# A change to a kernel

A Trainium2 kernel in raw Bass. Each change is traced through the code before it is run; then its result is given, and at the end why.

## The reference

~~~python
import numpy as np
import jax
import jax.numpy as jnp
def _softmax(x, axis=-1):
    return jax.nn.softmax(x, axis=axis)
def _gelu(x):
    return jax.nn.gelu(x, approximate=True)
def _silu(x):
    return jax.nn.silu(x)
def _sigmoid(x):
    return jax.nn.sigmoid(x)
def _layernorm(x, axis=-1, eps=1e-05):
    m = jnp.mean(x, axis=axis, keepdims=True)
    v = jnp.var(x, axis=axis, keepdims=True)
    return (x - m) / jnp.sqrt(v + eps)
def _scatter_add(tgt, idx, src, axis=0):
    return tgt.at[idx].add(src)
def _segment_sum(src, seg, n):
    return jax.ops.segment_sum(src, seg, n)
kernel_name = 'mk_adj_resnorm_d1_adj_r2_49085e'
def setup_inputs(seed: int=0):
    np.random.seed(seed)
    _w = jnp.asarray
    def _rec_inputs():
        import jax
        import jax.numpy as jnp
        _gk = jax.random.key(seed)
        x = -0.0006008 + 1.001 * jax.random.normal(jax.random.fold_in(_gk, 1), (8192, 128), jnp.float32)
        _a = jax.random.bernoulli(jax.random.fold_in(_gk, 2), 0.000976562, (8192, 8192))
        _a = jnp.logical_or(_a, jnp.eye(8192, dtype=bool))
        _af = _a.astype(jnp.float32)
        _af = _af * jax.random.uniform(jax.random.fold_in(_gk, 3), (8192, 8192), jnp.float32, 0.05, 1)
        adj = _af
        return (x, adj)
    x, adj = _rec_inputs()
    def _L0_gnn_setup():
        import jax, jax.numpy as jnp
        import numpy as np
        N = 5000
        F = 128
        key = jax.random.key(seed)
        k1, k2 = jax.random.split(key)
        x = jax.random.normal(k1, (N, F), dtype=jnp.float32)
        A = jax.random.uniform(k2, (N, N), dtype=jnp.float32)
        W = jnp.ones((F,), dtype=jnp.float32)
        return {'input': x, 'A': A, 'W': W}
    _L0_gnn_all = _L0_gnn_setup()
    _L0_gnn_in = {k: v for k, v in _L0_gnn_all.items() if k in ('W',)}
    del _L0_gnn_all
    return {'x': x, 'adj': adj, 'L0_gnn_W': _L0_gnn_in['W']}
def reference(x, adj, L0_gnn_W):
    import jax
    import jax.numpy as jnp
    def _L0_gnn_ref(input, A, W):
        import jax, jax.numpy as jnp
        import numpy as np
        N = 5000
        F = 128
        hidden = input * W
        return A @ hidden
    x = _layernorm(x + _L0_gnn_ref(x, adj, L0_gnn_W), axis=-1)
    return x
_drawn_inputs = setup_inputs
def setup_inputs(seed=0):
    import zlib
    import numpy as np
    out = dict(_drawn_inputs(seed))
    spreads = {'L0_gnn_W': (1.0, 0.2)}
    factors = {}
    for name, (base, spread) in spreads.items():
        noise = np.random.default_rng([zlib.crc32(name.encode()), seed]).standard_normal(out[name].shape)
        drawn = base * np.exp(spread * noise) if base else spread * noise
        out[name] = jnp.asarray(drawn.astype(out[name].dtype))
    for name, factor in factors.items():
        out[name] = (out[name] * factor).astype(out[name].dtype)
    return out
~~~

## The kernel

This version passes the check below.

~~~python
from contextlib import ExitStack
import concourse.bass as bass
from concourse import mybir
F32 = mybir.dt.float32
F32R = mybir.dt.float32r
ALU = mybir.AluOpType
ACT = mybir.ActivationFunctionType
P = 128
ROWS = 512
CHUNKS = 4
EPS = 1e-5
LINE = 2048
RAW = 6
HI = 3
LO = 3
XSEMS = 4
BANKS = 6
FIRST = 4
FINE = 3
APART = 12
LAST = 3
COPY_AFTER = 2
TURN_AFTER = 2
STATS_AFTER = 4
ROOT_AFTER = 6
NORM_AFTER = 7
STORE_AFTER = 16
def resnorm_program(nc, x, adj, w, ident, out):
    _, NC, F = x.shape
    TILES = adj.shape[0]
    TPG = NC // CHUNKS
    GROUPS = TILES // TPG
    BLOCKS = ROWS // P
    assert F == P and FINE <= min(FIRST, RAW) and GROUPS * ROWS == NC * P
    def tile_at(t):
        if t < FIRST * TPG:
            return t % FIRST, t // FIRST
        return t // TPG, t % TPG
    def last_tile(g):
        return FIRST * (TPG - 1) + g if g < FIRST else (g + 1) * TPG - 1
    def epilogue_from(g):
        if g == 0:
            return last_tile(FIRST - 1)
        return max(last_tile(g), epilogue_from(g - 1) + APART)
    def epilogue_of(t, after):
        return [g for g in range(GROUPS - 1) if epilogue_from(g) + after == t]
    def steps(t):
        if t < FINE:
            return [(slice(c, c + 1), t * CHUNKS + c + 1) for c in range(CHUNKS)]
        return [(slice(0, CHUNKS), made(t))]
    def made(t):
        return (t + 1) * CHUNKS if t < FINE else FINE * CHUNKS + t - FINE + 1
    WHOLE = [(g, 0, BLOCKS) for g in range(GROUPS - 1)]
    HALVES = [(GROUPS - 1, 0, BLOCKS // 2), (GROUPS - 1, BLOCKS // 2, BLOCKS)]
    def unit(g, b0):
        return g + (1 if b0 else 0)
    def last_bank(h):
        return (GROUPS + h) % BANKS
    with ExitStack() as ctx:
        def sb(name, shape, dt=F32, align=LINE):
            return ctx.enter_context(nc.sbuf_tensor(name, shape, dt, align_bytes=align))
        def sem(name):
            return ctx.enter_context(nc.semaphore(name))
        x_sb = sb("x_sb", [P, NC, F])
        x_hi = sb("x_hi", [P, NC, F], F32R)
        x_lo = sb("x_lo", [P, NC, F], F32R)
        raw = sb("raw", [P, RAW, CHUNKS, ROWS])
        a_hi = sb("a_hi", [P, HI, CHUNKS, ROWS], F32R)
        a_lo = sb("a_lo", [P, LO, CHUNKS, ROWS], F32R)
        yT = sb("yT", [P, ROWS])
        z = sb("z", [P, BLOCKS, F])
        o_sb = sb("o_sb", [P, BLOCKS, F])
        ident_sb = sb("ident_sb", [P, P])
        w_sb = sb("w_sb", [P, 1], align=32)
        stats = sb("stats", [P, BLOCKS, 6], align=32)
        moments = sb("moments", [P, BLOCKS, 2], align=32)
        neg_half = sb("neg_half", [P, BLOCKS], align=32)
        root = sb("root", [P, BLOCKS], align=32)
        rstd0 = sb("rstd0", [P, BLOCKS], align=32)
        newton = sb("newton", [P, BLOCKS], align=32)
        rstd = sb("rstd", [P, BLOCKS], align=32)
        eps = sb("eps", [P, 1], align=32)
        sums = ctx.enter_context(nc.psum_tensor("sums", [P, BANKS, ROWS], F32))
        turned = ctx.enter_context(nc.psum_tensor("turned", [P, BLOCKS, F], F32))
        consts_loaded = sem("consts_loaded")
        x_loaded = [sem(f"x_loaded{i}") for i in range(XSEMS)]
        first_loaded = [[sem(f"first_loaded{t}_{c}") for c in range(CHUNKS)] for t in range(FINE)]
        tile_loaded = [sem(f"tile_loaded{s}") for s in range(RAW)]
        x_hi_made = sem("x_hi_made")
        x_lo_made = sem("x_lo_made")
        hi_made = sem("hi_made")
        lo_made = sem("lo_made")
        tile_used = sem("tile_used")
        sums_copied = sem("sums_copied")
        sums_turned = sem("sums_turned")
        eps_made = sem("eps_made")
        half_summed = sem("half_summed")
        half_joined = sem("half_joined")
        z_made = sem("z_made")
        stats_made = sem("stats_made")
        moments_made = sem("moments_made")
        neg_half_made = sem("neg_half_made")
        root_made = sem("root_made")
        rstd0_made = sem("rstd0_made")
        newton_made = sem("newton_made")
        rstd_made = sem("rstd_made")
        rows_made = sem("rows_made")
        rows_stored = sem("rows_stored")
        CONSTS = 2 * 16
        def tile_landed(t):
            return 16 * (t // RAW + (0 if t % RAW < FINE else 1))
        block = ctx.enter_context(nc.Block())
        @block.sync
        def _(sp):
            def load_x(k):
                if k >= XSEMS:
                    sp.wait_ge(x_hi_made, k - XSEMS + 1)
                cs = slice(k * CHUNKS, (k + 1) * CHUNKS)
                sp.dma_start(x_sb[:, cs], x[:, cs]).then_inc(x_loaded[k % XSEMS], 16)
            def load(t):
                g, k = tile_at(t)
                if t >= RAW:
                    sp.wait_ge(lo_made, made(t - RAW))
                if t < FINE:
                    for c in range(CHUNKS):
                        sp.dma_start(raw[:, t, c], adj[g * TPG + k, :, c]).then_inc(first_loaded[t][c], 16)
                else:
                    sp.dma_start(raw[:, t % RAW], adj[g * TPG + k]).then_inc(tile_loaded[t % RAW], 16)
            def store(g, b0, b1):
                sp.wait_ge(rows_made, g * BLOCKS + b1)
                sp.dma_start(out[g, :, b0:b1], o_sb[:, b0:b1]).then_inc(rows_stored, 16)
            for t in range(TILES):
                g, k = tile_at(t)
                if g == 0:
                    load_x(k)
                load(t)
                if t == 2 * FIRST:
                    sp.dma_start(w_sb[:, :], w).then_inc(consts_loaded, 16)
                    sp.dma_start(ident_sb[:, :], ident).then_inc(consts_loaded, 16)
                for done in epilogue_of(t, STORE_AFTER):
                    store(*WHOLE[done])
            for done in range(GROUPS - 1):
                if epilogue_from(done) + STORE_AFTER >= TILES:
                    store(*WHOLE[done])
            for half in HALVES:
                store(*half)
            sp.wait_ge(rows_stored, 16 * (GROUPS + 1))
        @block.scalar
        def _(act):
            def split_x(k):
                cs = slice(k * CHUNKS, (k + 1) * CHUNKS)
                act.wait_ge(x_loaded[k % XSEMS], 16 * (k // XSEMS + 1))
                act.activation(x_hi[:, cs], x_sb[:, cs], ACT.Copy).then_inc(x_hi_made, 1)
            def split_tile(t):
                if t >= HI:
                    act.wait_ge(tile_used, t - HI + 1)
                for chunks, _ in steps(t):
                    if t < FINE:
                        act.wait_ge(first_loaded[t][chunks.start], 16)
                    else:
                        act.wait_ge(tile_loaded[t % RAW], tile_landed(t))
                    act.activation(a_hi[:, t % HI, chunks], raw[:, t % RAW, chunks], ACT.Copy)\
                       .then_inc(hi_made, 1)
            def copy_sums(g):
                act.wait_ge(tile_used, last_tile(g) + 1 if g < GROUPS - 1 else TILES - LAST)
                if g:
                    act.wait_ge(sums_turned, g)
                else:
                    act.wait_ge(consts_loaded, CONSTS)
                act.activation(yT[:, :], sums[:, g % BANKS], ACT.Copy, scale=w_sb[:, 0:1])\
                   .then_inc(sums_copied, 1)
            def take_root(g, b0, b1):
                act.wait_ge(moments_made, g * BLOCKS + b1)
                if g and b0 == 0:
                    act.wait_ge(rstd_made, g)
                act.activation(root[:, b0:b1], moments[:, b0:b1, 1], ACT.Sqrt, bias=eps[:, 0:1])\
                   .then_inc(root_made, 1)
            act.wait_ge(eps_made, 1)
            act.activation(root[0:1, 0:1], nc.const_aps.tensor(1.0, (1, 1), F32), ACT.Sqrt)
            for t in range(TILES):
                g, k = tile_at(t)
                if g == 0:
                    split_x(k)
                split_tile(t)
                for done in epilogue_of(t, COPY_AFTER):
                    copy_sums(done)
                for done in epilogue_of(t, ROOT_AFTER):
                    take_root(*WHOLE[done])
            copy_sums(GROUPS - 1)
            for half in HALVES:
                take_root(*half)
        @block.gpsimd
        def _(pool):
            for k in range(TPG):
                cs = slice(k * CHUNKS, (k + 1) * CHUNKS)
                pool.wait_ge(x_hi_made, k + 1)
                pool.tensor_tensor(x_lo[:, cs], x_sb[:, cs], x_hi[:, cs].bitcast(F32),
                                   ALU.subtract).then_inc(x_lo_made, 1)
        @block.vector
        def _(vec):
            def split_tile(t):
                if t >= LO:
                    vec.wait_ge(tile_used, t - LO + 1)
                for chunks, count in steps(t):
                    vec.wait_ge(hi_made, count)
                    vec.tensor_tensor(a_lo[:, t % LO, chunks], raw[:, t % RAW, chunks],
                                      a_hi[:, t % HI, chunks].bitcast(F32), ALU.subtract).then_inc(lo_made, 1)
            def join(g, b0, b1):
                h = unit(0, b0)
                vec.wait_ge(half_summed, h + 1)
                vec.wait_ge(sums_copied, GROUPS)
                vec.scalar_tensor_tensor(out=yT[:, b0 * P:b1 * P], in0=sums[:, last_bank(h), b0 * P:b1 * P],
                                         scalar=w_sb[:, 0:1], in1=yT[:, b0 * P:b1 * P],
                                         op0=ALU.mult, op1=ALU.add).then_inc(half_joined, 1)
            def residual(g, b0, b1):
                vec.wait_ge(sums_turned, unit(g, b0) + 1)
                vec.tensor_tensor(z[:, b0:b1], turned[:, b0:b1], x_sb[:, g * BLOCKS + b0:g * BLOCKS + b1],
                                  ALU.add).then_inc(z_made, 1)
                vec.wait_ge(z_made, unit(g, b0) + 1)
            def statistics(b0, b1):
                for b in range(b0, b1):
                    vec.bn_stats(stats[:, b], z[:, b]).then_inc(stats_made, 1)
            def variance(g, b0, b1):
                for b in range(b0, b1):
                    vec.wait_ge(stats_made, g * BLOCKS + b + 1)
                    vec.bn_aggr(moments[:, b], stats[:, b]).then_inc(moments_made, 1)
                vec.wait_ge(moments_made, g * BLOCKS + b1)
                vec.tensor_scalar(neg_half[:, b0:b1], moments[:, b0:b1, 1], -0.5, -0.5 * EPS,
                                  ALU.mult, ALU.add).then_inc(neg_half_made, 1)
            def refine(g, b0, b1):
                u = unit(g, b0)
                vec.wait_ge(root_made, u + 1)
                vec.reciprocal(rstd0[:, b0:b1], root[:, b0:b1]).then_inc(rstd0_made, 1)
                vec.wait_ge(rstd0_made, u + 1)
                vec.wait_ge(neg_half_made, u + 1)
                vec.tensor_tensor(newton[:, b0:b1], neg_half[:, b0:b1], rstd0[:, b0:b1], ALU.mult)\
                   .then_inc(newton_made, 1)
                vec.wait_ge(newton_made, 2 * u + 1)
                vec.tensor_tensor(newton[:, b0:b1], newton[:, b0:b1], rstd0[:, b0:b1], ALU.mult)\
                   .then_inc(newton_made, 1)
                vec.wait_ge(newton_made, 2 * u + 2)
                vec.scalar_tensor_tensor(out=rstd[:, b0:b1], in0=newton[:, b0:b1], scalar=1.5,
                                         in1=rstd0[:, b0:b1], op0=ALU.add, op1=ALU.mult)\
                   .then_inc(rstd_made, 1)
            def rows(g, b0, b1):
                vec.wait_ge(rstd_made, unit(g, b0) + 1)
                if g:
                    vec.wait_ge(rows_stored, 16 * g)
                for b in range(b0, b1):
                    vec.tensor_scalar(o_sb[:, b], z[:, b], moments[:, b, 0:1], rstd[:, b:b + 1],
                                      ALU.subtract, ALU.mult).then_inc(rows_made, 1)
            vec.memset(eps[:, :], EPS).then_inc(eps_made, 1)
            for t in range(TILES):
                split_tile(t)
                for done in epilogue_of(t, STATS_AFTER):
                    residual(*WHOLE[done])
                    statistics(0, BLOCKS // 2)
                for done in epilogue_of(t, STATS_AFTER + 1):
                    statistics(BLOCKS // 2, BLOCKS)
                    variance(*WHOLE[done])
                for done in epilogue_of(t, NORM_AFTER):
                    refine(*WHOLE[done])
                for done in epilogue_of(t, NORM_AFTER + 1):
                    rows(*WHOLE[done])
            first, second = HALVES
            join(*first)
            residual(*first)
            statistics(*first[1:])
            variance(*first)
            refine(*first)
            rows(*first)
            join(*second)
            residual(*second)
            statistics(*second[1:])
            variance(*second)
            refine(*second)
            rows(*second)
        @block.tensor
        def _(pe):
            def products(t):
                g, k = tile_at(t)
                bank = g % BANKS
                final = last_tile(g) if g < GROUPS - 1 else TILES - LAST - 1
                if g == 0:
                    pe.wait_ge(x_hi_made, k + 1)
                if k == 0 and g >= BANKS:
                    pe.wait_ge(sums_copied, g - BANKS + 1)
                def high(chunks):
                    for c in range(chunks.start, chunks.stop):
                        pe.matmul(sums[:, bank], x_hi[:, k * CHUNKS + c], a_hi[:, t % HI, c],
                                  start=(k == 0 and c == 0), stop=False)
                def low(chunks):
                    for c in range(chunks.start, chunks.stop):
                        mm = pe.matmul(sums[:, bank], x_hi[:, k * CHUNKS + c], a_lo[:, t % LO, c],
                                       start=False, stop=(t == final and c == CHUNKS - 1))
                    return mm
                def rest_of_x():
                    if g == 0:
                        pe.wait_ge(x_lo_made, k + 1)
                    for c in range(CHUNKS):
                        mm = pe.matmul(sums[:, bank], x_lo[:, k * CHUNKS + c], a_hi[:, t % HI, c],
                                       start=False, stop=False)
                    return mm
                if t < FINE:
                    for chunks, count in steps(t):
                        pe.wait_ge(hi_made, count)
                        high(chunks)
                        pe.wait_ge(lo_made, count)
                        low(chunks)
                    mm = rest_of_x()
                else:
                    pe.wait_ge(hi_made, made(t))
                    high(slice(0, CHUNKS))
                    rest_of_x()
                    pe.wait_ge(lo_made, made(t))
                    mm = low(slice(0, CHUNKS))
                mm.then_inc(tile_used, 1)
            def last_products(t, b0, b1, between=None):
                _, k = tile_at(t)
                rows = slice(b0 * P, b1 * P)
                bank = last_bank(unit(0, b0))
                pe.wait_ge(hi_made, made(t))
                for c in range(CHUNKS):
                    pe.matmul(sums[:, bank, rows], x_hi[:, k * CHUNKS + c], a_hi[:, t % HI, c, rows],
                              start=(t == TILES - LAST and c == 0), stop=False)
                for c in range(CHUNKS):
                    pe.matmul(sums[:, bank, rows], x_lo[:, k * CHUNKS + c], a_hi[:, t % HI, c, rows],
                              start=False, stop=False)
                if between:
                    turn(*between)
                pe.wait_ge(lo_made, made(t))
                for c in range(CHUNKS):
                    mm = pe.matmul(sums[:, bank, rows], x_hi[:, k * CHUNKS + c], a_lo[:, t % LO, c, rows],
                                   start=False, stop=(t == TILES - 1 and c == CHUNKS - 1))
                return mm
            def turn(g, b0, b1):
                if g < GROUPS - 1:
                    pe.wait_ge(sums_copied, g + 1)
                else:
                    pe.wait_ge(half_joined, unit(0, b0) + 1)
                if g == 0:
                    pe.wait_ge(consts_loaded, CONSTS)
                elif b0 == 0:
                    pe.wait_ge(z_made, g)
                for b in range(b0, b1):
                    mm = pe.transpose(turned[:, b], yT[:, b * P:(b + 1) * P], ident_sb[:, :])
                mm.then_inc(sums_turned, 1)
            for t in range(TILES - LAST):
                products(t)
                for done in epilogue_of(t, TURN_AFTER):
                    turn(*WHOLE[done])
            first, second = HALVES
            for t in range(TILES - LAST, TILES):
                mm = last_products(t, *first[1:])
            mm.then_inc(half_summed, 1)
            for t in range(TILES - LAST, TILES):
                mm = last_products(t, *second[1:], between=first if t == TILES - LAST else None)
            mm.then_inc(half_summed, 1)
            turn(*second)
def kernel(x, adj, L0_gnn_W):
    import numpy as np
    import concourse.bacc as bacc
    from concourse.bass_utils import run_bass_kernel_spmd
    n, f = x.shape
    groups, chunks = n // ROWS, n // P
    arrays = {
        "x_l": np.ascontiguousarray(np.asarray(x).reshape(chunks, P, f).transpose(1, 0, 2)),
        "adj_l": np.ascontiguousarray(
            np.asarray(adj).reshape(groups, ROWS, chunks // CHUNKS, CHUNKS, P).transpose(0, 2, 4, 3, 1)
        ).reshape(groups * chunks // CHUNKS, P, CHUNKS, ROWS),
        "w_l": np.asarray(L0_gnn_W).reshape(f, 1),
        "ident_l": np.eye(P, dtype=np.float32),
    }
    nc = bacc.Bacc("TRN2", target_bir_lowering=False, num_devices=1)
    aps = [nc.dram_tensor(name, a.shape, F32, kind="ExternalInput").ap() for name, a in arrays.items()]
    out = nc.dram_tensor("out_l", [groups, P, ROWS // P, f], F32, kind="ExternalOutput").ap()
    resnorm_program(nc, *aps, out)
    r = run_bass_kernel_spmd(nc, [arrays], core_ids=[0])
    return r.results[0]["out_l"].transpose(0, 2, 1, 3).reshape(n, f)
~~~

## The check

Each version is built for the chip and then run in the instruction-level simulator with its race detector on. The run must end, and the outputs must be finite and agree with the reference within bounds. A version can fail by a data race, a semaphore race, a deadlock, NaN or inf, wrong values, a read of memory that it has not written, or a refusal by the build. The simulator fills memory that was never written with NaN and refuses most reads of bytes that still belong to an earlier tile.

## Change 1, to the kernel above

~~~diff
--- before.py
+++ after.py
@@ -14,10 +14,12 @@
 HI = 3
 LO = 3
 XSEMS = 4
-BANKS = 6
-FIRST = 4
-FINE = 3
-APART = 12
+BANKS = 7
+FIRST = 6
+FINE = 4
+HALVED = 8
+APART = 10
+WARM = (9, 3, 5)
 LAST = 3
 COPY_AFTER = 2
 TURN_AFTER = 2
@@ -25,17 +27,18 @@
 ROOT_AFTER = 6
 NORM_AFTER = 7
 STORE_AFTER = 16
-def resnorm_program(nc, x, adj, w, ident, out):
-    _, NC, F = x.shape
-    TILES = adj.shape[0]
-    TPG = NC // CHUNKS
+def tile_at(t, tpg):
+    if t < FIRST * tpg:
+        return t % FIRST, t // FIRST
+    return t // tpg, t % tpg
+def resnorm_program(nc, x, head, adj, w, ident, out):
+    _, TPG, F = x.shape
+    F //= CHUNKS
+    TILES = FINE + adj.shape[0]
     GROUPS = TILES // TPG
     BLOCKS = ROWS // P
-    assert F == P and FINE <= min(FIRST, RAW) and GROUPS * ROWS == NC * P
-    def tile_at(t):
-        if t < FIRST * TPG:
-            return t % FIRST, t // FIRST
-        return t // TPG, t % TPG
+    assert F == P and GROUPS == TPG and CHUNKS * F == ROWS
+    assert FINE <= min(FIRST, RAW) and FINE + HALVED == 2 * RAW and FIRST < BANKS
     def last_tile(g):
         return FIRST * (TPG - 1) + g if g < FIRST else (g + 1) * TPG - 1
     def epilogue_from(g):
@@ -44,12 +47,12 @@
         return max(last_tile(g), epilogue_from(g - 1) + APART)
     def epilogue_of(t, after):
         return [g for g in range(GROUPS - 1) if epilogue_from(g) + after == t]
-    def steps(t):
-        if t < FINE:
-            return [(slice(c, c + 1), t * CHUNKS + c + 1) for c in range(CHUNKS)]
-        return [(slice(0, CHUNKS), made(t))]
-    def made(t):
-        return (t + 1) * CHUNKS if t < FINE else FINE * CHUNKS + t - FINE + 1
+    def pieces(t):
+        n = CHUNKS if t < FINE else 2 if t < FINE + HALVED else 1
+        return [slice(i * CHUNKS // n, (i + 1) * CHUNKS // n) for i in range(n)]
+    def made(t, i=None):
+        before = sum(len(pieces(u)) for u in range(min(t, FINE + HALVED))) + max(t - FINE - HALVED, 0)
+        return before + (len(pieces(t)) if i is None else i + 1)
     WHOLE = [(g, 0, BLOCKS) for g in range(GROUPS - 1)]
     HALVES = [(GROUPS - 1, 0, BLOCKS // 2), (GROUPS - 1, BLOCKS // 2, BLOCKS)]
     def unit(g, b0):
@@ -61,14 +64,14 @@
             return ctx.enter_context(nc.sbuf_tensor(name, shape, dt, align_bytes=align))
         def sem(name):
             return ctx.enter_context(nc.semaphore(name))
-        x_sb = sb("x_sb", [P, NC, F])
-        x_hi = sb("x_hi", [P, NC, F], F32R)
-        x_lo = sb("x_lo", [P, NC, F], F32R)
+        x_sb = sb("x_sb", [P, TPG, CHUNKS * F])
+        x_hi = sb("x_hi", [P, TPG, CHUNKS * F], F32R)
+        x_lo = sb("x_lo", [P, TPG, CHUNKS * F], F32R)
         raw = sb("raw", [P, RAW, CHUNKS, ROWS])
         a_hi = sb("a_hi", [P, HI, CHUNKS, ROWS], F32R)
         a_lo = sb("a_lo", [P, LO, CHUNKS, ROWS], F32R)
         yT = sb("yT", [P, ROWS])
-        z = sb("z", [P, BLOCKS, F])
+        z = sb("z", [P, BLOCKS * F])
         o_sb = sb("o_sb", [P, BLOCKS, F])
         ident_sb = sb("ident_sb", [P, P])
         w_sb = sb("w_sb", [P, 1], align=32)
@@ -81,11 +84,14 @@
         rstd = sb("rstd", [P, BLOCKS], align=32)
         eps = sb("eps", [P, 1], align=32)
         sums = ctx.enter_context(nc.psum_tensor("sums", [P, BANKS, ROWS], F32))
-        turned = ctx.enter_context(nc.psum_tensor("turned", [P, BLOCKS, F], F32))
+        turned = ctx.enter_context(nc.psum_tensor("turned", [P, BLOCKS * F], F32))
         consts_loaded = sem("consts_loaded")
         x_loaded = [sem(f"x_loaded{i}") for i in range(XSEMS)]
         first_loaded = [[sem(f"first_loaded{t}_{c}") for c in range(CHUNKS)] for t in range(FINE)]
+        half_loaded = [[sem(f"half_loaded{s}_{h}") for h in range(2)] for s in range(RAW)]
         tile_loaded = [sem(f"tile_loaded{s}") for s in range(RAW)]
+        first_x_loaded = sem("first_x_loaded")
+        zeros_made = sem("zeros_made")
         x_hi_made = sem("x_hi_made")
         x_lo_made = sem("x_lo_made")
         hi_made = sem("hi_made")
@@ -107,30 +113,43 @@
         rows_made = sem("rows_made")
         rows_stored = sem("rows_stored")
         CONSTS = 2 * 16
-        def tile_landed(t):
-            return 16 * (t // RAW + (0 if t % RAW < FINE else 1))
+        def piece_landed(t, i):
+            if t < FINE:
+                return first_loaded[t][i], 16
+            if t < FINE + HALVED:
+                return half_loaded[t % RAW][i], 16 * (1 if t < FINE + RAW else 2)
+            return tile_loaded[t % RAW], 16 * (t // RAW - 1)
+        def hi_of(t, chunks):
+            if t < TILES - 2:
+                return a_hi[:, t % HI, chunks]
+            return (x_lo if t == TILES - 1 else x_hi)[:, 0:CHUNKS][:, chunks]
+        def lo_of(t, chunks):
+            if t < TILES - 1:
+                return a_lo[:, t % LO, chunks]
+            return x_lo[:, CHUNKS:2 * CHUNKS][:, chunks]
         block = ctx.enter_context(nc.Block())
         @block.sync
         def _(sp):
             def load_x(k):
                 if k >= XSEMS:
-                    sp.wait_ge(x_hi_made, k - XSEMS + 1)
-                cs = slice(k * CHUNKS, (k + 1) * CHUNKS)
-                sp.dma_start(x_sb[:, cs], x[:, cs]).then_inc(x_loaded[k % XSEMS], 16)
+                    sp.wait_ge(x_hi_made, k - XSEMS + 2)
+                fs = slice(F if k == 0 else 0, CHUNKS * F)
+                sp.dma_start(x_sb[:, k, fs], x[:, k, fs]).then_inc(x_loaded[k % XSEMS], 16)
             def load(t):
-                g, k = tile_at(t)
                 if t >= RAW:
                     sp.wait_ge(lo_made, made(t - RAW))
-                if t < FINE:
-                    for c in range(CHUNKS):
-                        sp.dma_start(raw[:, t, c], adj[g * TPG + k, :, c]).then_inc(first_loaded[t][c], 16)
-                else:
-                    sp.dma_start(raw[:, t % RAW], adj[g * TPG + k]).then_inc(tile_loaded[t % RAW], 16)
+                for i, cs in enumerate(pieces(t)):
+                    landed, _ = piece_landed(t, i)
+                    if t >= FINE:
+                        sp.dma_start(raw[:, t % RAW, cs], adj[t - FINE, :, cs]).then_inc(landed, 16)
+                    elif (t, i) != (0, 0):
+                        sp.dma_start(raw[:, t, i], head[t, i]).then_inc(landed, 16)
             def store(g, b0, b1):
                 sp.wait_ge(rows_made, g * BLOCKS + b1)
                 sp.dma_start(out[g, :, b0:b1], o_sb[:, b0:b1]).then_inc(rows_stored, 16)
+            sp.dma_start(x_sb[:, 0, 0:F], x[:, 0, 0:F]).then_inc(first_x_loaded, 16)
             for t in range(TILES):
-                g, k = tile_at(t)
+                g, k = tile_at(t, TPG)
                 if g == 0:
                     load_x(k)
                 load(t)
@@ -148,19 +167,20 @@
         @block.scalar
         def _(act):
             def split_x(k):
-                cs = slice(k * CHUNKS, (k + 1) * CHUNKS)
+                fs = slice(F if k == 0 else 0, CHUNKS * F)
                 act.wait_ge(x_loaded[k % XSEMS], 16 * (k // XSEMS + 1))
-                act.activation(x_hi[:, cs], x_sb[:, cs], ACT.Copy).then_inc(x_hi_made, 1)
+                act.activation(x_hi[:, k, fs], x_sb[:, k, fs], ACT.Copy).then_inc(x_hi_made, 1)
             def split_tile(t):
-                if t >= HI:
+                if t >= TILES - 2:
+                    act.wait_ge(tile_used, (GROUPS - 1) * TPG + 2 * CHUNKS)
+                elif t >= HI:
                     act.wait_ge(tile_used, t - HI + 1)
-                for chunks, _ in steps(t):
-                    if t < FINE:
-                        act.wait_ge(first_loaded[t][chunks.start], 16)
-                    else:
-                        act.wait_ge(tile_loaded[t % RAW], tile_landed(t))
-                    act.activation(a_hi[:, t % HI, chunks], raw[:, t % RAW, chunks], ACT.Copy)\
-                       .then_inc(hi_made, 1)
+                for i, cs in enumerate(pieces(t)):
+                    landed, count = piece_landed(t, i)
+                    act.wait_ge(landed, count)
+                    act.activation(hi_of(t, cs), raw[:, t % RAW, cs], ACT.Copy).then_inc(hi_made, 1)
+                    if (t, i) == (0, 0):
+                        split_x(0)
             def copy_sums(g):
                 act.wait_ge(tile_used, last_tile(g) + 1 if g < GROUPS - 1 else TILES - LAST)
                 if g:
@@ -177,9 +197,11 @@
                    .then_inc(root_made, 1)
             act.wait_ge(eps_made, 1)
             act.activation(root[0:1, 0:1], nc.const_aps.tensor(1.0, (1, 1), F32), ACT.Sqrt)
+            act.wait_ge(first_x_loaded, 16)
+            act.activation(x_hi[:, 0, 0:F], x_sb[:, 0, 0:F], ACT.Copy).then_inc(x_hi_made, 1)
             for t in range(TILES):
-                g, k = tile_at(t)
-                if g == 0:
+                g, k = tile_at(t, TPG)
+                if g == 0 and k > 0:
                     split_x(k)
                 split_tile(t)
                 for done in epilogue_of(t, COPY_AFTER):
@@ -192,19 +214,19 @@
         @block.gpsimd
         def _(pool):
             for k in range(TPG):
-                cs = slice(k * CHUNKS, (k + 1) * CHUNKS)
-                pool.wait_ge(x_hi_made, k + 1)
-                pool.tensor_tensor(x_lo[:, cs], x_sb[:, cs], x_hi[:, cs].bitcast(F32),
-                                   ALU.subtract).then_inc(x_lo_made, 1)
+                pool.wait_ge(x_hi_made, k + 2)
+                if k == TPG - 1:
+                    pool.wait_ge(tile_used, 1)
+                pool.tensor_tensor(x_lo[:, k], x_sb[:, k], x_hi[:, k].bitcast(F32), ALU.subtract).then_inc(x_lo_made, 1)
         @block.vector
         def _(vec):
             def split_tile(t):
-                if t >= LO:
+                if LO <= t < TILES - 1:
                     vec.wait_ge(tile_used, t - LO + 1)
-                for chunks, count in steps(t):
-                    vec.wait_ge(hi_made, count)
-                    vec.tensor_tensor(a_lo[:, t % LO, chunks], raw[:, t % RAW, chunks],
-                                      a_hi[:, t % HI, chunks].bitcast(F32), ALU.subtract).then_inc(lo_made, 1)
+                for i, cs in enumerate(pieces(t)):
+                    vec.wait_ge(hi_made, made(t, i))
+                    vec.tensor_tensor(lo_of(t, cs), raw[:, t % RAW, cs],
+                                      hi_of(t, cs).bitcast(F32), ALU.subtract).then_inc(lo_made, 1)
             def join(g, b0, b1):
                 h = unit(0, b0)
                 vec.wait_ge(half_summed, h + 1)
@@ -214,12 +236,12 @@
                                          op0=ALU.mult, op1=ALU.add).then_inc(half_joined, 1)
             def residual(g, b0, b1):
                 vec.wait_ge(sums_turned, unit(g, b0) + 1)
-                vec.tensor_tensor(z[:, b0:b1], turned[:, b0:b1], x_sb[:, g * BLOCKS + b0:g * BLOCKS + b1],
+                vec.tensor_tensor(z[:, b0 * F:b1 * F], turned[:, b0 * F:b1 * F], x_sb[:, g, b0 * F:b1 * F],
                                   ALU.add).then_inc(z_made, 1)
                 vec.wait_ge(z_made, unit(g, b0) + 1)
             def statistics(b0, b1):
                 for b in range(b0, b1):
-                    vec.bn_stats(stats[:, b], z[:, b]).then_inc(stats_made, 1)
+                    vec.bn_stats(stats[:, b], z[:, b * F:(b + 1) * F]).then_inc(stats_made, 1)
             def variance(g, b0, b1):
                 for b in range(b0, b1):
                     vec.wait_ge(stats_made, g * BLOCKS + b + 1)
@@ -247,8 +269,9 @@
                 if g:
                     vec.wait_ge(rows_stored, 16 * g)
                 for b in range(b0, b1):
-                    vec.tensor_scalar(o_sb[:, b], z[:, b], moments[:, b, 0:1], rstd[:, b:b + 1],
+                    vec.tensor_scalar(o_sb[:, b], z[:, b * F:(b + 1) * F], moments[:, b, 0:1], rstd[:, b:b + 1],
                                       ALU.subtract, ALU.mult).then_inc(rows_made, 1)
+            vec.memset(x_lo[:, TPG - 1].bitcast(F32), 0.0).then_inc(zeros_made, 1)
             vec.memset(eps[:, :], EPS).then_inc(eps_made, 1)
             for t in range(TILES):
                 split_tile(t)
@@ -277,60 +300,69 @@
             rows(*second)
         @block.tensor
         def _(pe):
+            def zeros(n):
+                for _ in range(n):
+                    pe.matmul(sums[:, BANKS - 1], x_lo[:, TPG - 1, 0:P], x_lo[:, TPG - 1], start=True, stop=True)
             def products(t):
-                g, k = tile_at(t)
+                g, k = tile_at(t, TPG)
                 bank = g % BANKS
                 final = last_tile(g) if g < GROUPS - 1 else TILES - LAST - 1
-                if g == 0:
-                    pe.wait_ge(x_hi_made, k + 1)
+                if g == 0 and k > 0:
+                    pe.wait_ge(x_hi_made, k + 2)
                 if k == 0 and g >= BANKS:
                     pe.wait_ge(sums_copied, g - BANKS + 1)
                 def high(chunks):
                     for c in range(chunks.start, chunks.stop):
-                        pe.matmul(sums[:, bank], x_hi[:, k * CHUNKS + c], a_hi[:, t % HI, c],
+                        pe.matmul(sums[:, bank], x_hi[:, k, c * F:(c + 1) * F], hi_of(t, c),
                                   start=(k == 0 and c == 0), stop=False)
                 def low(chunks):
                     for c in range(chunks.start, chunks.stop):
-                        mm = pe.matmul(sums[:, bank], x_hi[:, k * CHUNKS + c], a_lo[:, t % LO, c],
+                        mm = pe.matmul(sums[:, bank], x_hi[:, k, c * F:(c + 1) * F], lo_of(t, c),
                                        start=False, stop=(t == final and c == CHUNKS - 1))
                     return mm
                 def rest_of_x():
                     if g == 0:
                         pe.wait_ge(x_lo_made, k + 1)
                     for c in range(CHUNKS):
-                        mm = pe.matmul(sums[:, bank], x_lo[:, k * CHUNKS + c], a_hi[:, t % HI, c],
+                        mm = pe.matmul(sums[:, bank], x_lo[:, k, c * F:(c + 1) * F], hi_of(t, c),
                                        start=False, stop=False)
                     return mm
                 if t < FINE:
-                    for chunks, count in steps(t):
-                        pe.wait_ge(hi_made, count)
-                        high(chunks)
-                        pe.wait_ge(lo_made, count)
-                        low(chunks)
+                    for i, cs in enumerate(pieces(t)):
+                        if t == 0 and i < len(WARM):
+                            zeros(WARM[i])
+                        if t == 0 and i < 2:
+                            pe.wait_ge(x_hi_made, i + 1)
+                        pe.wait_ge(hi_made, made(t, i))
+                        high(cs)
+                        pe.wait_ge(lo_made, made(t, i))
+                        low(cs)
                     mm = rest_of_x()
                 else:
-                    pe.wait_ge(hi_made, made(t))
-                    high(slice(0, CHUNKS))
+                    for i, cs in enumerate(pieces(t)):
+                        pe.wait_ge(hi_made, made(t, i))
+                        high(cs)
                     rest_of_x()
-                    pe.wait_ge(lo_made, made(t))
-                    mm = low(slice(0, CHUNKS))
+                    for i, cs in enumerate(pieces(t)):
+                        pe.wait_ge(lo_made, made(t, i))
+                        mm = low(cs)
                 mm.then_inc(tile_used, 1)
             def last_products(t, b0, b1, between=None):
-                _, k = tile_at(t)
+                _, k = tile_at(t, TPG)
                 rows = slice(b0 * P, b1 * P)
                 bank = last_bank(unit(0, b0))
                 pe.wait_ge(hi_made, made(t))
                 for c in range(CHUNKS):
-                    pe.matmul(sums[:, bank, rows], x_hi[:, k * CHUNKS + c], a_hi[:, t % HI, c, rows],
+                    pe.matmul(sums[:, bank, rows], x_hi[:, k, c * F:(c + 1) * F], hi_of(t, c)[:, rows],
                               start=(t == TILES - LAST and c == 0), stop=False)
                 for c in range(CHUNKS):
-                    pe.matmul(sums[:, bank, rows], x_lo[:, k * CHUNKS + c], a_hi[:, t % HI, c, rows],
+                    pe.matmul(sums[:, bank, rows], x_lo[:, k, c * F:(c + 1) * F], hi_of(t, c)[:, rows],
                               start=False, stop=False)
                 if between:
                     turn(*between)
                 pe.wait_ge(lo_made, made(t))
                 for c in range(CHUNKS):
-                    mm = pe.matmul(sums[:, bank, rows], x_hi[:, k * CHUNKS + c], a_lo[:, t % LO, c, rows],
+                    mm = pe.matmul(sums[:, bank, rows], x_hi[:, k, c * F:(c + 1) * F], lo_of(t, c)[:, rows],
                                    start=False, stop=(t == TILES - 1 and c == CHUNKS - 1))
                 return mm
             def turn(g, b0, b1):
@@ -343,8 +375,9 @@
                 elif b0 == 0:
                     pe.wait_ge(z_made, g)
                 for b in range(b0, b1):
-                    mm = pe.transpose(turned[:, b], yT[:, b * P:(b + 1) * P], ident_sb[:, :])
+                    mm = pe.transpose(turned[:, b * F:(b + 1) * F], yT[:, b * P:(b + 1) * P], ident_sb[:, :])
                 mm.then_inc(sums_turned, 1)
+            pe.wait_ge(zeros_made, 1)
             for t in range(TILES - LAST):
                 products(t)
                 for done in epilogue_of(t, TURN_AFTER):
@@ -363,11 +396,14 @@
     from concourse.bass_utils import run_bass_kernel_spmd
     n, f = x.shape
     groups, chunks = n // ROWS, n // P
+    tiles = chunks // CHUNKS
+    adj_t = np.asarray(adj).reshape(groups, ROWS, tiles, CHUNKS, P).transpose(0, 2, 4, 3, 1)
+    order = [tile_at(t, tiles) for t in range(groups * tiles)]
     arrays = {
-        "x_l": np.ascontiguousarray(np.asarray(x).reshape(chunks, P, f).transpose(1, 0, 2)),
-        "adj_l": np.ascontiguousarray(
-            np.asarray(adj).reshape(groups, ROWS, chunks // CHUNKS, CHUNKS, P).transpose(0, 2, 4, 3, 1)
-        ).reshape(groups * chunks // CHUNKS, P, CHUNKS, ROWS),
+        "x_l": np.ascontiguousarray(np.asarray(x).reshape(chunks, P, f).transpose(1, 0, 2))
+               .reshape(P, tiles, CHUNKS * f),
+        "head_l": np.stack([adj_t[g, k].transpose(1, 0, 2) for g, k in order[:FINE]]),
+        "adj_l": np.stack([adj_t[g, k] for g, k in order[FINE:]]),
         "w_l": np.asarray(L0_gnn_W).reshape(f, 1),
         "ident_l": np.eye(P, dtype=np.float32),
     }
~~~

### Trace

1. Hunks in order.
   - Constants: `BANKS` 7, `FIRST` 6, `FINE` 4, `HALVED` 8, `APART` 10, `WARM`.
   - `tile_at` moves to module level. `head` becomes an input and `TILES = FINE + adj.shape[0]`.
   - `steps` is replaced by `pieces` and `made(t, i)`.
   - `x_sb`, `x_hi`, `x_lo`, `z` and `turned` are reshaped at equal size.
   - New semaphores: `half_loaded`, `first_x_loaded`, `zeros_made`. New helpers: `piece_landed`, `hi_of`, `lo_of`.
   - Sync: x tile 0 loads in two parts, and adjacency loads go by piece.
   - Scalar: x tile 0 is split in two parts; the last two tiles go to `x_hi`/`x_lo`.
   - GpSimd: waits are `k + 2`, plus `tile_used` for the last k.
   - Vector: memset of `x_lo[:, TPG - 1]`, and new operands.
   - Tensor: `zeros` warm-up matmuls into bank 6, and piecewise products.
   - Host: `head_l` and a reordered `adj_l`.

2. Sizes. NC = 64, TPG = 16, GROUPS = 16, TILES = 4 + 252 = 256, F = 512 // 4 = 128. `x_sb` was 64*128 elements and is now 16*512, the same 32 KiB. SBUF does not grow. PSUM holds 7 banks of sums plus one of `turned`, which is 8 of 8. It fits. Semaphores come to about 61.

3. Host order. `order[:4]` is (0,0), (1,0), (2,0), (3,0), and `adj[t - FINE]` begins at tile 4. `head[t, i]` is [P, 512] after the `transpose(1, 0, 2)` of [P, CHUNKS, ROWS]. That matches `raw[:, t, i]`. The inputs reach `resnorm_program` in dictionary order x, head, adj, w, ident, as its signature names them.

4. Piece counts. `made(0, 0)` = 1, `made(3)` = 16, `made(4)` = 18, `made(11)` = 32, `made(12)` = 33. Landing counts: tiles 4 to 9 use slots 4,5,0,1,2,3 of `half_loaded` with 16; tiles 10 and 11 use slots 4 and 5 with 32; tile 12 uses `tile_loaded[0]` with 16*(2-1) = 16; tile 16 uses slot 4 with 16; tile 18 uses slot 0 with 32. Each count equals the loads made on that semaphore, if each load is issued. Reuse of a slot waits on `lo_made` of the tile six earlier, which itself followed the landing, so two loads do not share a semaphore in flight.

5. Is every piece actually loaded? In `load(t)` at t = 0, `pieces(0)` gives i = 0..3. The branch `if t >= FINE` is false. The next is `elif (t, i) != (0, 0):`. For i = 1, 2, 3 the DMAs `raw[:, 0, i] <- head[0, i]` are issued with their increments. For i = 0 the condition is false and nothing is issued. The special case implies that another place must issue `head[0, 0]`.

6. Search for that other place. Sync's only new line ahead of the loop is `sp.dma_start(x_sb[:, 0, 0:F], x[:, 0, 0:F]).then_inc(first_x_loaded, 16)`, which loads x. The scalar block starts with `act.wait_ge(eps_made, 1)`, the Sqrt activation, `act.wait_ge(first_x_loaded, 16)` and a Copy; it has no DMA. `split_x`, `split_tile`, `copy_sums` and `take_root` have none either. GpSimd's whole loop is two kinds of wait and a `tensor_tensor`. Vector adds a memset. Tensor adds matmuls. The unchanged lines between hunks come from the earlier code, where only sync issues DMAs and only `load` increments `first_loaded`. No instruction loads `head[0, 0]` into `raw[:, 0, 0]` or increments `first_loaded[0][0]`.

7. Who waits on it? Scalar at t = 0, i = 0: `landed, count = piece_landed(t, i)` returns `first_loaded[0][0], 16`, then `act.wait_ge(landed, count)`. The value stays 0. Scalar never issues the first `hi_of(0, ...)` activation, and `split_x(0)` after it is never reached, so `hi_made` stays 0 and `x_hi_made` stays 1.

8. The stop spreads. Vector runs the memsets of `x_lo` and `eps` and then waits at `vec.wait_ge(hi_made, made(t, i))` with 1. Tensor waits for `zeros_made`, issues `zeros(9)`, passes `x_hi_made >= 1`, and waits for `hi_made >= 1`. GpSimd waits for `x_hi_made >= 2`. Sync loads x tiles 0 to 3 as t = 0, 6, 12, 18 would bring them, but at t = 6 `sp.wait_ge(lo_made, made(t - RAW))` needs 4 and has 0. All five engines are stopped. No reader ever touches `raw[:, 0, 0]`, so this is not an unwritten read.

9. Does anything fail before that? The warm-up matmuls read `x_lo[:, TPG - 1]`, which the Vector memset wrote as F32 zeros through a bitcast, ordered by `pe.wait_ge(zeros_made, 1)`. Shapes are [P, 128] and [P, 512], one bank. Whether the builder objects to F32R operands written under F32 is something the Trainium skill does not say. GpSimd's later write of `x_lo[:, 15]` waits for `tile_used >= 1`, after the zeros. Bank 6 is next used by group 6 at t = 96 with start true, in tensor program order; the skill's TensorE page states that matmuls complete in program order.

10. Remaining x counts. `load_x(4)` waits for `x_hi_made >= 2`, met when tile 0's second part is split, so `x_loaded[0]` is reused safely. Products of group 0 with k > 0 wait for `k + 2`; t = 0 waits for 1 and then 2 over its first pieces. These close.

11. Reuse at the end. Tiles 254 and 255 put high parts in `x_hi[:, 0:4]` and `x_lo[:, 0:4]`, and tile 255's low part goes in `x_lo[:, 4:8]`. Scalar waits for `tile_used >= 15*16 + 8 = 248`, so products 240..247 with k = 0..7 are complete. Later products read k = 8..15. Vector's write for 255 follows `hi_made`, which follows that wait. Closed.

12. Epilogues and banks. `epilogue_from`: 95, 105, ..., 225 for g = 13, then max(239, 235) = 239 for g = 14. Group 7 enters bank 0 at t = 112 after `sums_copied >= 1`, copied at t = 97. Group 15 uses bank 1. The halves use banks 16 % 7 = 2 and 3, last held by groups 9 and 10, copied at 187 and 197; group 14's `sums_copied >= 8` and group 15's `>= 9` sit earlier in tensor order, and `turn(10)` at t = 197 waits for `sums_copied >= 11`. Closed. The store of group 14 falls at 255, inside the loop.

13. Weighing. Counts, ranges, bank reuse and the reuse of x buffers hold. One fault is certain on every schedule: `first_loaded[0][0]` is awaited for 16 and has no incrementer, so scalar stops at its first tile piece and every engine stops behind it. The only rival is a build objection to the F32 memset feeding F32R matmuls, which no printed line supports. The forecast is a hang.

Verdict before the run: it deadlocks (chance of passing: 2 in 100).

### Result

The version deadlocked.

~~~text
DeadlockException: Deadlock detected!
simulate(): machine quiescent with 51 timeline(s) still parked — deadlock:
  core 0 I-1586: parked on SemWait { wait: SyncWait { sync_type: semaphore, id: 141, ant_name: Some("x_hi_made"), wait_mode: sem_ge_imm, wait_value: Some(2), wait_reg: None }, receive_overhead_ns: 35 }
  core 0 I-1623: parked on SemWait { wait: SyncWait { sync_type: semaphore, id: 143, ant_name: Some("hi_made"), wait_mode: sem_ge_imm, wait_value: Some(1), wait_reg: None }, receive_overhead_ns: 7 }
[cut]
~~~

## Trying a fix

Steps 5 to 8 found this fault. I-1586's `x_hi_made` 2 is GpSimd's first wait; I-1623's `hi_made` 1 fits Vector or Tensor. Both follow from the missing `head[0, 0]` load. Sync can supply it before the loop, keeping the special case.

~~~diff
--- before.py
+++ after.py
@@ -148,4 +148,5 @@
                 sp.wait_ge(rows_made, g * BLOCKS + b1)
                 sp.dma_start(out[g, :, b0:b1], o_sb[:, b0:b1]).then_inc(rows_stored, 16)
+            sp.dma_start(raw[:, 0, 0], head[0, 0]).then_inc(first_loaded[0][0], 16)
             sp.dma_start(x_sb[:, 0, 0:F], x[:, 0, 0:F]).then_inc(first_x_loaded, 16)
             for t in range(TILES):
~~~

The new load writes bytes that nothing used before, and its 16 meets the scalar wait on `first_loaded[0][0]`. Shapes match the loads of pieces 1 to 3, and no tile or semaphore is added. The remaining risk is a fault hidden behind the stop, in the reuse of `x_lo` or in the denser epilogues. Their waits close on recount, and the build had already reached simulation, so a pass is likely. Chance of passing: 93 in 100.

The patched version passed the check.

The run confirms that one load ahead of the loop ends the deadlock; the patched version was not run on a chip. The patch cures the fault: it supplies bytes and increments, and keeps the skip in `load`, so the piece is loaded once. Sync now issues the first part of x behind this load, which the fault did not require. No other piece is skipped. The attribution of `hi_made` to Vector or Tensor rests on their waits.

## Why change 1 failed

A wait for at least a count is met only by increments that sum to at least that count. Here scalar waits for 16 on `first_loaded[0][0]`, and `elif (t, i) != (0, 0):` skips the only DMA that would have supplied it. Before the change, `for c in range(CHUNKS):` issued a load for each chunk of every tile below `FINE`, with no exception. A chip would hang too: the debugging page of the Trainium skill lists unsatisfiable semaphore waits as a cause of hangs (not run).

The trace in hindsight. The forecast of a hang was right. Steps 5 to 7 decided it: the skipped load, the search for another issuer, and the wait for 16.

Step 8 has one false detail: "Sync loads x tiles 0 to 3". At t = 6 the order is `load_x(1)`, then `load(6)`, which waits for `lo_made` >= 4, so sync issues x tiles 0 and 1 alone. The same step names that stop, so its conclusion stands.

Step 9 left open whether the builder objects to F32R operands written under F32. The failing version reached the simulator, and the patched version passed with those lines in it, so that doubt is settled for this memset.

To carry over. When a load loop gains an exception for one piece, search every engine's block for the instruction that issues that piece and increments its semaphore, because the wait for it still stands.
